# A change to a kernel

A Trainium2 kernel in Tile. Each change is traced through the code before it is run; then its result is given, and at the end why.

## The inputs

The reference program's inputs, by name, type and shape:

~~~text
x: float32 [4, 512, 512]
ctx_1024: float32 [4, 512, 256]
g_xattn: float32 [4]
g_ffn: float32 [4]
L0_xattn_in_proj_w: float32 [512, 256]
L0_xattn_conv_w: float32 [512, 1, 4]
L0_xattn_conv_b: float32 [512]
L0_xattn_x_proj_w: float32 [48, 512]
L0_xattn_dt_proj_w: float32 [512, 16]
L0_xattn_dt_proj_b: float32 [512]
L0_xattn_A_log: float32 [512, 16]
L0_xattn_D: float32 [512]
L0_ffn_w_gate: float32 [512, 2048]
L0_ffn_w_up: float32 [512, 2048]
L0_ffn_w_down: float32 [2048, 512]
L1_xattn_Wq: float32 [128, 256]
L1_xattn_bq: float32 [128]
L1_xattn_Wk: float32 [128, 256]
L1_xattn_bk: float32 [128]
L1_ffn_gate_w: float32 [1408, 512]
L1_ffn_up_w: float32 [1408, 512]
L1_ffn_down_w: float32 [512, 1408]
L1_ffn_gate_s: float32 [1408]
L1_ffn_up_s: float32 [1408]
L1_ffn_down_s: float32 [512]
L2_xattn_in_proj_w: float32 [512, 256]
L2_xattn_conv_w: float32 [512, 4]
L2_xattn_conv_b: float32 [512]
L2_xattn_x_proj_w: float32 [48, 512]
L2_xattn_dt_proj_w: float32 [512, 16]
L2_xattn_dt_proj_b: float32 [512]
L2_xattn_A_log: float32 [512, 16]
L2_xattn_D: float32 [512]
L2_ffn_gate_w: float32 [512, 1536]
L2_ffn_up_w: float32 [512, 1536]
L2_ffn_down_w: float32 [1536, 512]
L2_ffn_gate_scale: float32 [1536]
L2_ffn_up_scale: float32 [1536]
L2_ffn_down_scale: float32 [512]
L3_xattn_Wq: float32 [512, 2048]
L3_xattn_Wk: float32 [256, 2048]
L3_xattn_Wv: float32 [256, 2048]
L3_xattn_Wo: float32 [2048, 512]
L3_xattn_gq: float32 [128]
L3_xattn_gk: float32 [128]
L3_ffn_w1: float32 [2048, 512]
L3_ffn_b1: float32 [2048]
L3_ffn_gamma: float32 [2048]
L3_ffn_beta: float32 [2048]
L3_ffn_w2: float32 [512, 2048]
L3_ffn_b2: float32 [512]
~~~

## The kernel

This version passes the check below.

~~~python
import math
from contextlib import ExitStack, contextmanager
import concourse.bass as bass
import concourse.tile as tile
from concourse import mybir
from concourse._compat import with_exitstack
from concourse.masks import make_identity
F32 = mybir.dt.float32
FR = mybir.dt.float32r
BF = mybir.dt.bfloat16
F8 = mybir.dt.float8e4
I32 = mybir.dt.int32
AF = mybir.ActivationFunctionType
ALU = mybir.AluOpType
AX = mybir.AxisListType
PSUM = bass.MemoryType.PSUM
DRAM = bass.MemoryType.DRAM
ADD, SUB, MUL = ALU.add, ALU.subtract, ALU.mult
B, S, D, CD = 4, 512, 512, 256
NT = S // 128
NST = 16
HEADS = 16
EPS = 1e-5
MAGIC = 1.5 * 2.0**23
LP_K = 0.0052326900274688853004
LP = [
    (1.0093577340282977199, 1.1060625023771559725),
    (-1.4247358406733458876, 2.7021038989313971821),
    (-2.3216866705878227242, 0.4324069044169433609),
    (-0.082251842358894131528, 3.2574691114714844395),
]
PAR_M = {"conv": 0, "cb": 16, "db": 20, "D": 24, "A": 28}
PAR_MW = 92
PAR_BQ, PAR_BK = 184, 185
PAR_G1, PAR_U1 = 186, 197
PAR_G2, PAR_U2 = 208, 220
PAR_GQ, PAR_GK = 232, 233
PAR_W = 234
MARKS = []
@with_exitstack
def tile_flamingo(ctx: ExitStack, tc: tile.TileContext, I, out, phases=None):
    nc = tc.nc
    v, s, g, pe, sy = nc.vector, nc.scalar, nc.gpsimd, nc.tensor, nc.sync
    pool = lambda name, **k: ctx.enter_context(tc.tile_pool(name=name, **k))
    cp = pool("const", bufs=1)
    xp = pool("x", bufs=8)
    xtp = pool("xT", bufs=4)
    wp = pool("w", bufs=7)
    tp = pool("t", bufs=7)
    wrp = pool("wr", bufs=4)
    smp = pool("sm", bufs=6)
    dr = pool("dr", bufs=1, space=DRAM)
    mb_p = pool("mb", bufs=1, space=PSUM)
    banks = {}
    @contextmanager
    def psum(**tags):
        with tc.tile_pool(name=nm("ps"), bufs=1, space=PSUM) as p:
            banks["pool"], banks["tags"] = p, tags
            yield
    def bank(tag, name):
        return banks["pool"].tile([128, 512], F32, tag=tag, name=nm(name), bufs=banks["tags"][tag])
    uid = [0]
    def nm(base):
        uid[0] += 1
        return f"{base}_{uid[0]}"
    def T(p, shape, dt, tag, name=None):
        return p.tile(shape, dt, tag=tag, name=nm(name or tag))
    def mmps(name="mm"):
        return bank("mm", name)
    def accps(name="acc"):
        return bank("acc", name)
    def mbps(name="mb"):
        if "mb" in banks.get("tags", {}):
            return bank("mb", name)
        return T(mb_p, [128, 512], F32, "mb", name)
    def t2():
        return T(tp, [128, 512], F32, "t2")
    def small(n):
        return T(smp, [128, n], F32, "sm")
    def small3(n):
        return T(smp, [128, n], F32, "sm3")
    def mark(label):
        MARKS.append((uid[0], label))
    side, pres = [], []
    credit = [0.0, 0.0]
    RATE = (0.75, 0.25)
    def tick(w):
        for q, r, i in ((side, RATE[0], 0), (pres, RATE[1], 1)):
            credit[i] += w * r
            while q and credit[i] > 0 and not any(k == (*q[0][0], "pre") for k, _ in pres if q is side):
                try:
                    credit[i] -= next(q[0][1])
                except StopIteration:
                    q.pop(0)
            if not q:
                credit[i] = 0.0
    filler = []
    fcredit = [0.0]
    def fill(w):
        if not filler:
            return
        fcredit[0] += w
        while filler and fcredit[0] > 0:
            try:
                fcredit[0] -= next(filler[0])
            except StopIteration:
                filler.pop(0)
    def fill_all():
        while filler:
            list(filler.pop(0))
        fcredit[0] = 0.0
    def finish(key):
        for q in (pres, side):
            while any(k == key for k, _ in q):
                list(q[0][1])
                q.pop(0)
    ident = cp.tile([128, 128], F32, name="ident")
    make_identity(nc, ident)
    ident_b = cp.tile([128, 128], BF, name="ident_b")
    v.tensor_copy(ident_b, ident)
    mhalf = cp.tile([128, 16], F32, name="mhalf")
    g.memset(mhalf, -0.5)
    ones = cp.tile([128, 1], F32, name="ones")
    v.memset(ones, 1.0)
    par = cp.tile([128, PAR_W], F32, name="par")
    sy.dma_start(par, I["par"])
    lpb = cp.tile([128, 4], F32, name="lpb")
    for i in range(4):
        v.memset(lpb[:, i : i + 1], LP[i][0])
    gt = cp.tile([128, 8], F32, name="gt")
    sy.dma_start(gt[:, 0:4], I["g_xattn"].partition_broadcast(128))
    sy.dma_start(gt[:, 4:8], I["g_ffn"].partition_broadcast(128))
    tg = cp.tile([128, 8], F32, name="tg")
    s.activation(tg, gt, AF.Tanh)
    tgh = cp.tile([128, 8], F32, name="tgh")
    v.tensor_scalar(tgh, tg, 0.5, None, op0=MUL)
    nA, cw, cb = [], [], []
    for l in range(2):
        o = l * PAR_MW
        a = cp.tile([128, 64], F32, name=f"nA{l}")
        s.activation(a, par[:, o + PAR_M["A"] : o + PAR_M["A"] + 64], AF.Exp)
        v.tensor_scalar(a, a, -1.0, None, op0=MUL)
        nA.append(a)
        c = cp.tile([128, 20], F32, name=f"cw{l}")
        v.tensor_scalar(c, par[:, o : o + 20], 0.5, None, op0=MUL)
        cw.append(c)
    hg1 = cp.tile([128, 11], F32, name="hg1")
    v.tensor_scalar(hg1, par[:, PAR_G1 : PAR_G1 + 11], 0.5, None, op0=MUL)
    gu1 = cp.tile([128, 11], F32, name="gu1")
    v.tensor_tensor(gu1, hg1, par[:, PAR_U1 : PAR_U1 + 11], op=MUL)
    hg2 = cp.tile([128, 12], F32, name="hg2")
    v.tensor_scalar(hg2, par[:, PAR_G2 : PAR_G2 + 12], 0.5, None, op0=MUL)
    gu2 = cp.tile([128, 12], F32, name="gu2")
    v.tensor_tensor(gu2, hg2, par[:, PAR_U2 : PAR_U2 + 12], op=MUL)
    gqk = cp.tile([128, 1], F32, name="gqk")
    v.scalar_tensor_tensor(
        gqk, par[:, PAR_GQ : PAR_GQ + 1], 1.0 / math.sqrt(128.0), par[:, PAR_GK : PAR_GK + 1], op0=MUL, op1=MUL
    )
    def ds_rep(n, c):
        r = t2()
        sy.dma_start(r, I[n].partition_broadcast(128))
        v.tensor_scalar(r, r, tg[:, c : c + 1], None, op0=MUL)
        return r
    scr = {}
    def dram(key, shape, dt):
        t = dr.tile(shape, dt, name=nm("d" + key), tag=nm("d"))
        return t
    def split(dst, src, raw_in_psum=False, lo_eng=None):
        s.copy(dst[:, 0], src)
        (lo_eng or v).tensor_tensor(dst[:, 1], src, dst[:, 0], op=SUB)
    def unit(kind, i, cols=512, p=None, tag="w"):
        t = T(p or wp, [128, 2, cols], FR, tag)
        key = (kind, i)
        if key not in scr:
            raw = T(wrp, [128, 512], F32, "wr")
            sy.dma_start(raw[:, :cols], I[kind][i])
            split(t, raw[:, :cols], lo_eng=g)
            scr[key] = dram(kind, [128, 2 * cols], F32)
            sy.dma_start(scr[key], t.rearrange("p a c -> p (a c)").bitcast(F32))
        else:
            sy.dma_start(t.rearrange("p a c -> p (a c)").bitcast(F32), scr[key])
        return t
    def unit8(kind, i, pair):
        t = T(wp, [128, 2, 512], FR, "w")
        key = (kind, i)
        if key not in scr:
            for j in range(2):
                raw = T(wrp, [128, 512], F32, "wr")
                sy.dma_start(raw, I[pair[j][0]][pair[j][1]])
                m = t2()
                v.tensor_scalar(m.bitcast(I32), raw.bitcast(I32), 0x7F800000, None, op0=ALU.bitwise_and)
                v.tensor_scalar(m, m, 2.0**-6, 1.5 * 2.0**20, op0=ALU.max, op1=MUL)
                v.tensor_tensor(raw, raw, m, op=ADD)
                v.tensor_tensor(t[:, j], raw, m, op=SUB)
            scr[key] = dram(kind, [128, 1024], F32)
            sy.dma_start(scr[key], t.rearrange("p a c -> p (a c)").bitcast(F32))
        else:
            sy.dma_start(t.rearrange("p a c -> p (a c)").bitcast(F32), scr[key])
        return t
    def unit_dtw(l, p):
        t = T(p, [128, 1, 512], FR, "mt")
        key = ("dtw", l)
        if key not in scr:
            raw = T(wrp, [128, 512], F32, "wr")
            sy.dma_start(raw[:80], I[f"M{l}_dtw"])
            s.copy(t[:80, 0], raw[:80])
            v.tensor_tensor(t[32:48, 0], raw[32:48], t[32:48, 0], op=SUB)
            scr[key] = dram("dtw", [80, 512], F32)
            sy.dma_start(scr[key], t[:80, 0].bitcast(F32))
        else:
            sy.dma_start(t[:80, 0].bitcast(F32), scr[key])
        return t
    def rsqrt(a, n):
        g.tensor_tensor(a, a, mhalf[:, :n], op=ALU.pow)
    def mm3(ps, lh, ll, rh, rl, start, stop):
        pe.matmul(ps, lh, rh, start=start, stop=False)
        pe.matmul(ps, lh, rl, start=False, stop=False)
        pe.matmul(ps, ll, rh, start=False, stop=stop)
    xsc = [dr.tile([128, 512], F32, name=f"xsc{i}", tag=f"xsc{i}") for i in range(16)]
    def load_x(b, first=False):
        xs = []
        for t in range(NT):
            x = T(xp, [128, 512], F32, "x")
            sy.dma_start(x, I["x"][b * NT + t] if first else xsc[b * NT + t])
            xs.append(x)
        return xs
    def store_x(b, xs):
        mark("st")
        for t in range(NT):
            sy.dma_start(xsc[b * NT + t], xs[t])
    def ln_stats(xs, small=small):
        n = len(xs)
        st = small(6 * n)
        mv = small(2 * n)
        for t in range(n):
            v.bn_stats(st[:, 6 * t : 6 * t + 6], xs[t])
            v.bn_aggr(mv[:, 2 * t : 2 * t + 2], st[:, 6 * t : 6 * t + 6])
        rs = small(2 * n)
        mv2 = mv.rearrange("p (t c) -> p t c", c=2)
        v.tensor_scalar(rs[:, :n], mv2[:, :, 1], EPS, None, op0=ADD)
        rsqrt(rs[:, :n], n)
        v.scalar_tensor_tensor(rs[:, n:], mv2[:, :, 0], -1.0, rs[:, :n], op0=MUL, op1=MUL)
        return rs, mv
    def ln(xs):
        rs, _ = ln_stats(xs)
        zs = []
        for t in range(len(xs)):
            z = t2()
            s.activation(z, xs[t], AF.Identity, scale=rs[:, t : t + 1], bias=rs[:, len(xs) + t : len(xs) + t + 1])
            zs.append(z)
        return zs
    def ln_T(xs, ps_of=None):
        zs = ln(xs)
        r = []
        for k in range(4):
            ps = (ps_of or accps)("lnT")
            for t in range(NT):
                pe.transpose(ps[:, t * 128 : t * 128 + 128], zs[t][:, k * 128 : k * 128 + 128], ident)
            u = T(xtp, [128, 2, 512], FR, "xT")
            split(u, ps)
            r.append(u)
            tick(1.5)
        fill(12.5)
        return r
    def down(b, xs, hs, ws, upd):
        for t in range(NT):
            ps = accps("down")
            n = len(hs)
            c = slice(t * 128, t * 128 + 128)
            for i in range(n):
                mm3(ps, hs[i][:, 0, c], hs[i][:, 1, c], ws[i][:, 0], ws[i][:, 1], i == 0, i == n - 1)
            upd(xs[t], ps)
            tick(1.2)
    def down_acc(acc, h, wh, wl, first, last):
        for t in range(NT):
            c = slice(t * 128, t * 128 + 128)
            pe.matmul(acc[t], h[:, 0, c], wh, start=first, stop=False)
            if wl is not None:
                pe.matmul(acc[t], h[:, 0, c], wl, start=False, stop=False)
            pe.matmul(acc[t], h[:, 1, c], wh, start=False, stop=last)
    def upd_tg(col):
        def f(x, ps):
            v.scalar_tensor_tensor(x, ps, col, x, op0=MUL, op1=ADD)
        return f
    def upd_ds(rep):
        def f(x, ps):
            q = t2()
            v.tensor_tensor(q, ps, rep, op=MUL)
            v.tensor_tensor(x, x, q, op=ADD)
        return f
    ysc = {}
    xin = {}
    def mamba_in(l, b):
        mark(f"in{l}{b}")
        cu = [unit("ctxT", 2 * b + k) for k in range(2)]
        iw = [unit(f"M{l}_in", k) for k in range(2)]
        for d in range(4):
            ps = mmps("in")
            c = slice(d * 128, d * 128 + 128)
            for k in range(2):
                mm3(ps, iw[k][:, 0, c], iw[k][:, 1, c], cu[k][:, 0], cu[k][:, 1], k == 0, k == 1)
            x = t2()
            s.copy(x, ps)
            xin[l, b, d] = dram("xin", [128, 512], F32)
            sy.dma_start(xin[l, b, d], x)
    mst = {}
    def mamba_pre(l, b, mp):
        mark(f"pre{l}{b}")
        M = lambda tag, shape=(128, 512), dt=F32: T(mp, list(shape), dt, tag)
        po = l * PAR_MW
        ud = []
        for d in range(4):
            xi = M("mt")
            sy.dma_start(xi, xin[l, b, d])
            cv = mbps(f"cv{l}{b}x")
            s.activation(cv, xi, AF.Identity, scale=cw[l][:, d * 4 + 3 : d * 4 + 4], bias=cw[l][:, 16 + d : 17 + d])
            for j in (1, 2, 3):
                v.scalar_tensor_tensor(
                    cv[:, j:], xi[:, : 512 - j], cw[l][:, d * 4 + 3 - j : d * 4 + 4 - j], cv[:, j:], op0=MUL, op1=ADD
                )
            u = M("mt")
            s.activation(u, cv, AF.Tanh)
            v.scalar_tensor_tensor(u, u, 1.0, cv, op0=ADD, op1=MUL)
            ud.append(dram("u", [128, 512], F32))
            sy.dma_start(ud[d], u)
            yield 2.6
        xw = M("mt")
        sy.dma_start(xw[:, :320], I[f"M{l}_xp"][0])
        xd = mbps("xd")
        for d in range(4):
            u = M("mt")
            sy.dma_start(u, ud[d])
            c = slice(d * 80, d * 80 + 80)
            pe.matmul(xd[:80], xw[:, c], u, start=d == 0, stop=d == 3)
        xf = M("mt")
        s.copy(xf[:80], xd[:80])
        st = M("mt", (128, 512), FR)
        s.copy(st[:80], xd[:80])
        v.tensor_tensor(st[64:80], xd[64:80], st[64:80], op=SUB)
        bcd = dram("bc", [32, 512], F32)
        sy.dma_start(bcd[0:16], xf[16:32])
        sy.dma_start(bcd[16:32], xf[48:64])
        dw = unit_dtw(l, mp)
        ysc[l, b] = [dram("y", [128, 512], F32) for d in range(4)]
        sc = []
        tmp = dram("dtp", [128, 4, 512], F32)
        for d in range(4):
            ps = mbps("dtp")
            pe.matmul(ps, dw[:80, 0, d * 128 : d * 128 + 128], st[:80], start=True, stop=True)
            x = M("mt")
            s.activation(x, ps, AF.Identity, bias=par[:, po + PAR_M["db"] + d : po + PAR_M["db"] + d + 1])
            sy.dma_start(tmp[:, d], x)
        yield 1.0
        for d in range(4):
            dt = M("mt")
            sy.dma_start(dt, tmp[:, d])
            t = M("mt")
            s.activation(t, dt, AF.Abs)
            s.activation(t, t, AF.Exp, scale=-1.0)
            s.activation(dt, dt, AF.Relu)
            ac = M("mt")
            for i in range(4):
                q = mbps(f"sq{l}{b}x")
                s.activation(q, t, AF.Square, bias=lpb[:, i : i + 1])
                v.scalar_tensor_tensor(ac, q, LP[i][1], t if i == 0 else ac, op0=ADD, op1=MUL)
            v.scalar_tensor_tensor(dt, ac, LP_K, dt, op0=MUL, op1=ADD)
            r = [dram("st", [128, 512], F32) for i in range(2)]
            sy.dma_start(r[0], dt)
            u = M("mt")
            sy.dma_start(u, ud[d])
            g.tensor_tensor(dt, dt, u, op=MUL)
            sy.dma_start(r[1], dt)
            g.tensor_scalar(u, u, par[:, po + PAR_M["D"] + d : po + PAR_M["D"] + d + 1], 0.0, op0=MUL, op1=ADD)
            sy.dma_start(ysc[l, b][d], u)
            sc.append(r)
            yield 3.4
        mst[l, b] = bcd, sc
    def mamba_scan(l, b, mp, red):
        mark(f"scan{l}{b}")
        M = lambda tag, shape=(128, 512), dt=F32: T(mp, list(shape), dt, tag)
        bcd, sc = mst[l, b]
        dts, us, ys = [], [], []
        for d in range(4):
            for tag, r, src in (("dt", dts, sc[d][0]), ("du", us, sc[d][1]), ("y", ys, ysc[l, b][d])):
                x = M(tag)
                sy.dma_start(x, src)
                r.append(x)
        for n in range(NST):
            bc = M("bc", (128, 2, 512))
            sy.dma_start(bc, bcd.rearrange("(c n) l -> n c l", c=2)[n].partition_broadcast(128))
            for d in range(4):
                ps = mbps()
                s.activation(ps, dts[d], AF.Exp, scale=nA[l][:, d * 16 + n : d * 16 + n + 1])
                db = T(mp, [128, 512], F32, "db", f"db{l}{b}x")
                g.tensor_tensor(db, us[d], bc[:, 0], op=MUL)
                v.tensor_tensor_scan(ps, ps, db, 0.0, MUL, ADD)
                v.tensor_tensor(db, ps, bc[:, 1], op=MUL)
                red(d).tensor_tensor(ys[d], ys[d], db, op=ADD)
                yield 1.2
        for d in range(4):
            sy.dma_start(ysc[l, b][d], ys[d])
    def xmamba(l, b, xs):
        mark(f"X{l}{b}")
        zs = ln(xs)
        for d in range(4):
            th = t2()
            s.activation(th, zs[d], AF.Tanh, scale=0.5)
            v.scalar_tensor_tensor(zs[d], th, 1.0, zs[d], op0=ADD, op1=MUL)
            y = t2()
            sy.dma_start(y, ysc[l, b][d])
            g.tensor_tensor(zs[d], zs[d], y, op=MUL)
        for t in range(NT):
            ps = mmps("xm")
            for d in range(4):
                pe.transpose(ps[:, d * 128 : d * 128 + 128], zs[d][:, t * 128 : t * 128 + 128], ident)
            col = tgh[:, 2 * l : 2 * l + 1]
            v.scalar_tensor_tensor(xs[t], ps, col, xs[t], op0=MUL, op1=ADD)
        fill(12.5)
    def gate_up(xT, gh, uh, gl=None, ul=None):
        gp = mmps("gate")
        up = mmps("up")
        for ps, wh, wl in ((gp, gh, gl), (up, uh, ul)):
            for k in range(4):
                c = slice(k * 128, k * 128 + 128)
                pe.matmul(ps, wh[:, c], xT[k][:, 0], start=k == 0, stop=False)
                pe.matmul(ps, wh[:, c], xT[k][:, 1], start=False, stop=wl is None and k == 3)
                if wl is not None:
                    pe.matmul(ps, wl[:, c], xT[k][:, 0], start=False, stop=k == 3)
        return gp, up
    def l0f(b, xs):
        mark(f"L0F{b}")
        xT = ln_T(xs, mmps)
        with tc.tile_pool(name=nm("r0"), bufs=4) as rp:
            acc = []
            def masked(c, hf, ha):
                cm = {}
                for i in range(4):
                    for j in range(i + 1, 4):
                        m = rp.tile([128, 512], BF, tag="cm", name=nm("cm"), bufs=7)
                        v.tensor_tensor(m, ha[i], ha[j], op=ALU.is_ge)
                        cm[i, j] = m
                for i, (p1, p2, o2, p3, o3, cmp, thr) in enumerate(
                    (
                        ((0, 1), (0, 2), ADD, (0, 3), ADD, ALU.is_ge, 2.0),
                        ((1, 2), (1, 3), ADD, (0, 1), SUB, ALU.is_ge, 1.0),
                        ((2, 3), (0, 2), SUB, (1, 2), SUB, ALU.is_ge, 0.0),
                        ((0, 3), (1, 3), ADD, (2, 3), ADD, ALU.is_le, 1.0),
                    )
                ):
                    m = rp.tile([128, 512], BF, tag="cm", name=nm("cm"), bufs=7)
                    v.tensor_tensor(m, cm[p1], cm[p2], op=o2)
                    v.tensor_tensor(m, m, cm[p3], op=o3)
                    v.scalar_tensor_tensor(hf[i], m, thr, hf[i], op0=cmp, op1=MUL)
                    u = rp.tile([128, 2, 512], FR, tag="h", name=nm("h"), bufs=3)
                    split(u, hf[i])
                    yield 4 * c + i, u
            todo, ready = [], []
            def step():
                if ready:
                    i, u, w = ready.pop(0)
                    down_acc(acc, u, w[:, 0], w[:, 1], i == 0, i == 15)
                while todo:
                    try:
                        i, u = next(todo[0])
                    except StopIteration:
                        todo.pop(0)
                        continue
                    ready.append((i, u, unit("L0_d", i)))
                    break
            for c in range(4):
                hf, ha = [], []
                for j in range(4):
                    wg = unit("L0_g", 4 * c + j)
                    wu = unit("L0_u", 4 * c + j)
                    gp, up = gate_up(xT, wg[:, 0], wu[:, 0], wg[:, 1], wu[:, 1])
                    h = rp.tile([128, 512], F32, tag="hf", name=nm("hf"), bufs=8)
                    s.activation(h, gp, AF.Tanh, scale=0.5)
                    v.scalar_tensor_tensor(h, h, 1.0, gp, op0=ADD, op1=MUL)
                    v.tensor_tensor(h, up, h, op=MUL)
                    a = rp.tile([128, 512], F32, tag="ha", name=nm("ha"), bufs=4)
                    s.activation(a, h, AF.Abs)
                    hf.append(h)
                    ha.append(a)
                    if c == 1 and j == 0:
                        acc += [accps() for t in range(NT)]
                    step()
                    tick(3.7)
                todo.append(masked(c, hf, ha))
            while todo or ready:
                step()
            for t in range(NT):
                upd_tg(tgh[:, 4:5])(xs[t], acc[t])
    def act_mul(hp, gp, up, hg, gu):
        h = t2()
        s.activation(h, gp, AF.Tanh, scale=hg)
        v.scalar_tensor_tensor(h, h, 1.0, gp, op0=ADD, op1=MUL)
        v.scalar_tensor_tensor(h, up, gu, h, op0=MUL, op1=MUL)
        u = hp.tile([128, 2, 512], FR, tag="h", name=nm("h"), bufs=3)
        split(u, h)
        return u
    def l1f(b, xs):
        mark(f"L1F{b}")
        xT = ln_T(xs)
        rep = ds_rep("L1_ds", 5)
        acc = [accps() for t in range(NT)]
        prev = None
        with tc.tile_pool(name=nm("r1"), bufs=3) as hp:
            for i in range(12):
                if i < 11:
                    wg = unit("L1_g", i)
                    wu = unit("L1_u", i)
                    gp, up = gate_up(xT, wg[:, 0], wu[:, 0], wg[:, 1], wu[:, 1])
                    u = act_mul(hp, gp, up, hg1[:, i : i + 1], gu1[:, i : i + 1])
                if prev is not None:
                    w = unit("L1_d", i - 1)
                    down_acc(acc, prev, w[:, 0], w[:, 1], i == 1, i == 11)
                prev = u
                tick(5.3)
            for t in range(NT):
                upd_ds(rep)(xs[t], acc[t])
    def l2f(b, xs):
        mark(f"L2F{b}")
        xT = ln_T(xs, mmps)
        rep = ds_rep("L2_ds", 6)
        acc = [accps() for t in range(NT)]
        prev = None
        with tc.tile_pool(name=nm("r2"), bufs=3) as hp:
            for i in range(13):
                if i < 12:
                    w = unit8("L2_gu", i, (("L2_g", i), ("L2_u", i)))
                    gp, up = gate_up(xT, w[:, 0], w[:, 1])
                    u = act_mul(hp, gp, up, hg2[:, i : i + 1], gu2[:, i : i + 1])
                if prev is not None:
                    k = i - 1
                    if k % 2 == 0:
                        wd = unit8("L2_d", k, (("L2_d", k), ("L2_d", k + 1)))
                    down_acc(acc, prev, wd[:, k % 2], None, k == 0, k == 11)
                prev = u
                tick(3.0)
            for t in range(NT):
                upd_ds(rep)(xs[t], acc[t])
    def scores(rp, q, k, rq=None):
        pt = []
        for t in range(NT):
            ps = mmps("S")
            c = slice(t * 128, t * 128 + 128)
            mm3(ps, q[:, 0, c], q[:, 1, c], k[:, 0], k[:, 1], True, True)
            mx = small(4)
            v.tensor_reduce(mx[:, 0:1], ps, AX.X, ALU.max)
            r = rq[:, t : t + 1] if rq is not None else 1.0
            v.tensor_scalar(mx[:, 1:2], mx[:, 0:1], r, -1.0, op0=MUL, op1=MUL)
            p = rp.tile([128, 512], F32, tag="P", name=nm("P"), bufs=7)
            s.activation(p, ps, AF.Exp, scale=r, bias=mx[:, 1:2], accum_out=mx[:, 2:3])
            v.reciprocal(mx[:, 3:4], mx[:, 2:3])
            g.tensor_scalar(p, p, mx[:, 3:4], 0.0, op0=MUL, op1=ADD)
            pt.append(p)
        return pt
    def p_T(rp, pt, emit):
        for kt in range(NT):
            ps = accps("pT")
            for t in range(NT):
                pe.transpose(ps[:, t * 128 : t * 128 + 128], pt[t][:, kt * 128 : kt * 128 + 128], ident)
            u = rp.tile([128, 2, 512], FR, tag="pt", name=nm("pt"), bufs=2)
            split(u, ps)
            emit(kt, u)
    asc = {}
    def l1attn(b, rp):
        mark(f"A{b}")
        cu = [unit("ctxT", 2 * b + k) for k in range(2)]
        qk = []
        for j, (n, bc) in enumerate((("q", PAR_BQ), ("k", PAR_BK))):
            w = unit("L1_" + n, 0, cols=256)
            ps = mmps()
            for k in range(2):
                c = slice(k * 128, k * 128 + 128)
                mm3(ps, w[:, 0, c], w[:, 1, c], cu[k][:, 0], cu[k][:, 1], k == 0, k == 1)
            u = rp.tile([128, 2, 512], FR, tag=n, name=nm(n), bufs=2)
            bias = par[:, bc : bc + 1]
            s.activation(u[:, 0], ps, AF.Identity, bias=bias)
            v.scalar_tensor_tensor(u[:, 1], ps, bias, u[:, 0], op0=ADD, op1=SUB)
            qk.append(u)
        def emit(kt, u):
            asc[b, kt] = dram("at", [128, 1024], F32)
            sy.dma_start(asc[b, kt], u.rearrange("p a c -> p (a c)").bitcast(F32))
        p_T(rp, scores(rp, qk[0], qk[1]), emit)
    def l1x(b, xs):
        mark(f"L1x{b}")
        xT = ln_T(xs)
        at = []
        for kt in range(4):
            t = T(wp, [128, 2, 512], FR, "w")
            sy.dma_start(t.rearrange("p a c -> p (a c)").bitcast(F32), asc[b, kt])
            at.append(t)
        acc = [accps() for t in range(NT)]
        for k in range(4):
            down_acc(acc, xT[k], at[k][:, 0], at[k][:, 1], k == 0, k == 3)
        for t in range(NT):
            upd_tg(tg[:, 1:2])(xs[t], acc[t])
    kd, vd = {}, {}
    def kv(b, fp):
        cu = [unit("ctxT", 2 * b + k, p=fp, tag="fc") for k in range(2)]
        for qd in range(4):
            wk = [unit("L3_k", 2 * qd + k, p=fp, tag="fw") for k in range(2)]
            kn = []
            ss = small3(32)
            for kt in range(NT):
                ps = mmps("K")
                c = slice(kt * 128, kt * 128 + 128)
                for k in range(2):
                    mm3(ps, cu[k][:, 0, c], cu[k][:, 1, c], wk[k][:, 0], wk[k][:, 1], k == 0, k == 1)
                n = T(fp, [128, 512], F32, "kn")
                s.copy(n, ps)
                for j in range(4):
                    cj = slice(j * 128, j * 128 + 128)
                    s.activation(ps[:, cj], ps[:, cj], AF.Square, accum_out=ss[:, 4 * kt + j : 4 * kt + j + 1])
                kn.append(n)
                yield 1.3
            v.tensor_scalar(ss[:, 16:], ss[:, :16], 1.0 / 128, EPS, op0=MUL, op1=ADD)
            rsqrt(ss[:, 16:], 16)
            for kt in range(NT):
                n = kn[kt].rearrange("p (j c) -> p j c", j=4)
                r = ss[:, 16 + 4 * kt : 20 + 4 * kt].unsqueeze(2).to_broadcast([128, 4, 128])
                v.tensor_tensor(n, n, r, op=MUL)
            wv = [unit("L3_v", 2 * qd + k, p=fp, tag="fw") for k in range(2)]
            for kt in range(NT):
                ps = mmps("V")
                c = slice(kt * 128, kt * 128 + 128)
                for k in range(2):
                    mm3(ps, cu[k][:, 0, c], cu[k][:, 1, c], wv[k][:, 0], wv[k][:, 1], k == 0, k == 1)
                u = T(fp, [128, 2, 512], FR, "fo")
                split(u, ps)
                vd[b, qd, kt] = dram("v", [128, 1024], F32)
                sy.dma_start(vd[b, qd, kt], u.rearrange("p a c -> p (a c)").bitcast(F32))
                yield 1.3
            for j in range(4):
                ps = mmps("kT")
                for kt in range(NT):
                    pe.transpose(ps[:, kt * 128 : kt * 128 + 128], kn[kt][:, j * 128 : j * 128 + 128], ident)
                u = T(fp, [128, 2, 512], FR, "fo")
                s.activation(u[:, 0], ps, AF.Copy, scale=gqk)
                v.scalar_tensor_tensor(u[:, 1], ps, gqk, u[:, 0], op0=MUL, op1=SUB)
                kd[b, 4 * qd + j] = dram("k", [128, 1024], F32)
                sy.dma_start(kd[b, 4 * qd + j], u.rearrange("p a c -> p (a c)").bitcast(F32))
                yield 0.5
    def l3x(b, xs, xT):
        mark(f"L3x{b}")
        with tc.tile_pool(name=nm("r3"), bufs=2) as rp:
            def spilled(tag, src, bufs):
                u = rp.tile([128, 2, 512], FR, tag=tag, name=nm(tag), bufs=bufs)
                sy.dma_start(u.rearrange("p a c -> p (a c)").bitcast(F32), src)
                return u
            def qk(hd):
                ku = spilled("k", kd[b, hd], 2)
                wq = unit("L3_q", hd)
                ps = mmps("Q")
                for k in range(4):
                    c = slice(k * 128, k * 128 + 128)
                    mm3(ps, wq[:, 0, c], wq[:, 1, c], xT[k][:, 0], xT[k][:, 1], k == 0, k == 3)
                qu = rp.tile([128, 2, 512], FR, tag="q", name=nm("q"), bufs=2)
                split(qu, ps)
                sq = t2()
                s.activation(sq, ps, AF.Square)
                ps2 = accps("sq")
                for t in range(NT):
                    pe.matmul(ps2[:, t : t + 1], sq[:, t * 128 : t * 128 + 128], ones, start=True, stop=True)
                rq = small(4)
                v.tensor_scalar(rq, ps2[:, 0:4], 1.0 / 128, EPS, op0=MUL, op1=ADD)
                rsqrt(rq, 4)
                return qu, ku, rq
            def pv(hd, vs, pt):
                po = bank("po", "po")
                j = hd % 4
                def emit(kt, u):
                    c = slice(j * 128, j * 128 + 128)
                    mm3(po, vs[kt][:, 0, c], vs[kt][:, 1, c], u[:, 0], u[:, 1], kt == 0, kt == 3)
                p_T(rp, pt, emit)
                ou = rp.tile([128, 2, 512], FR, tag="h", name=nm("h"), bufs=5)
                split(ou, po)
                return ou
            vals = lambda qd: [spilled("v", vd[b, qd, kt], 4) for kt in range(NT)]
            nxt = qk(0)
            vs = vals(0)
            pt = scores(rp, *nxt)
            nxt = qk(1)
            outs = []
            for hd in range(HEADS):
                outs.append(pv(hd, vs, pt))
                tick(2.5)
                if hd < HEADS - 1:
                    pt = scores(rp, *nxt)
                if hd < HEADS - 2:
                    nxt = qk(hd + 2)
                tick(2.5)
                if hd % 4 == 3:
                    if hd < HEADS - 1:
                        vs = vals(hd // 4 + 1)
                    ws = [unit("L3_o", hd - 3 + j) for j in range(4)]
                    down(b, xs, outs, ws, upd_tg(tg[:, 3:4]))
                    outs = []
    bl = {}
    def l3f_prep(mp):
        mark("w3")
        def raw2(n, i):
            r = T(mp, [128, 2, 512], F32, "bc")
            for j in range(2):
                sy.dma_start(r[:, j], I["L3_" + n][i + j])
            return r
        for n in ("w1", "w2"):
            sm = T(cp, [128, 8], F32, "sum" + n)
            for i in range(8):
                raw = raw2(n, 2 * i)
                s.activation(raw, raw, AF.Abs, accum_out=sm[:, i : i + 1])
                yield 0.3
            tot = T(cp, [128, 4], F32, "tot" + n)
            v.tensor_reduce(tot[:, 0:1], sm, AX.X, ADD)
            g.partition_all_reduce(tot[:, 1:2], tot[:, 0:1], channels=128, reduce_op=bass.bass_isa.ReduceOp.add)
            v.tensor_scalar(tot[:, 2:3], tot[:, 1:2], 1.0 / (2048 * 512), EPS, op0=MUL, op1=ALU.max)
            v.reciprocal(tot[:, 3:4], tot[:, 2:3])
            bl[n, "mean"] = tot[:, 2:3]
            for u in range(4):
                q = T(mp, [128, 4, 512], F8, "mt")
                for i in range(2):
                    raw = raw2(n, 4 * u + 2 * i)
                    v.tensor_scalar(raw, raw, tot[:, 3:4], 1.0, op0=MUL, op1=ALU.min)
                    v.tensor_scalar(raw, raw, -1.0, MAGIC, op0=ALU.max, op1=ADD)
                    v.tensor_scalar(q[:, 2 * i : 2 * i + 2], raw, -MAGIC, None, op0=ADD, saturate=False)
                    yield 2.0
                bl[n, u] = dram("q" + n, [128, 2048], F8)
                sy.dma_start(bl[n, u], q.rearrange("p a c -> p (a c)"))
    def act_quant_scale(x, n, apply_abs_in, out_sc, wmean):
        v.tensor_scalar(out_sc[:, 2:3], apply_abs_in, EPS, None, op0=ALU.max)
        v.reciprocal(out_sc[:, 3:4], out_sc[:, 2:3])
        v.tensor_scalar(out_sc[:, 0:1], out_sc[:, 3:4], 127.0, None, op0=MUL)
        v.scalar_tensor_tensor(out_sc[:, 1:2], out_sc[:, 2:3], 1.0 / 127.0, wmean, op0=MUL, op1=MUL)
    def l3f_weights(lp):
        ws = {}
        for n in ("w1", "w2"):
            for u in range(4):
                t = lp.tile([128, 4, 512], F8, name=f"q{n}{u}", bufs=1)
                sy.dma_start(t.rearrange("p a c -> p (a c)"), bl[n, u])
                ws[n, u] = t
        return ws
    def l3f(b, lp, ws, ps_of=mbps):
        mark(f"L3F{b}")
        def rep(n, f, w=1024):
            r = lp.tile([128, 1024], F32, tag="rep", name=nm("rep"), bufs=2)
            sy.dma_start(r[:, :w], I["L3_" + n][w * f : w * f + w].partition_broadcast(128))
            return r[:, :w]
        def turned(x, pool_tag, bufs):
            pb = ps_of("pb").bitcast(BF)[:, :512]
            for k in range(4):
                pe.transpose(pb[:, k * 128 : k * 128 + 128], x[:, k * 128 : k * 128 + 128], ident_b)
            r = lp.tile([128, 512], BF, tag=pool_tag, name=nm(pool_tag), bufs=bufs)
            s.copy(r, pb)
            return r
        for t in range(NT):
            x = T(xp, [128, 512], F32, "x")
            sy.dma_start(x, xsc[b * NT + t])
            rs, _ = ln_stats([x], small3)
            y = T(lp, [128, 2048], F32, "Y")
            z = y[:, 0:512]
            s.activation(z, x, AF.Identity, scale=rs[:, 0:1], bias=rs[:, 1:2])
            sc = small3(8)
            v.tensor_reduce(sc[:, 4:5], z, AX.X, ALU.max, apply_absolute_value=True)
            act_quant_scale(z, 512, sc[:, 4:5], sc, bl["w1", "mean"])
            v.tensor_scalar(z, z, sc[:, 0:1], MAGIC, op0=MUL, op1=ADD)
            zb = T(lp, [128, 512], BF, "q16")
            v.tensor_scalar(zb, z, -MAGIC, 127.0, op0=ADD, op1=ALU.min)
            xq = turned(zb, "yT", 4)
            yield 2.5
            for f in range(4):
                c = slice(f * 512, f * 512 + 512)
                if f % 2 == 0:
                    b1r = rep("b1", f // 2)
                ps = ps_of("l1")
                for k in range(4):
                    pe.matmul(ps, xq[:, k * 128 : k * 128 + 128], ws["w1", k][:, f], start=k == 0, stop=k == 3)
                r = slice(f % 2 * 512, f % 2 * 512 + 512)
                v.scalar_tensor_tensor(y[:, c], ps, sc[:, 1:2], b1r[:, r], op0=MUL, op1=ADD)
                yield 0.7
            s.activation(y, y, AF.Gelu)
            st = small3(24)
            for f in range(4):
                v.bn_stats(st[:, 6 * f : 6 * f + 6], y[:, f * 512 : f * 512 + 512])
            m2 = small3(8)
            v.bn_aggr(m2[:, 0:2], st)
            v.tensor_scalar(m2[:, 2:3], m2[:, 1:2], EPS, None, op0=ADD)
            rsqrt(m2[:, 2:3], 1)
            v.scalar_tensor_tensor(m2[:, 3:4], m2[:, 0:1], -1.0, m2[:, 2:3], op0=MUL, op1=MUL)
            yield 2.7
            for f in range(2):
                c = slice(f * 1024, f * 1024 + 1024)
                s.activation(y[:, c], y[:, c], AF.Identity, scale=m2[:, 2:3], bias=m2[:, 3:4])
                g.tensor_tensor(y[:, c], y[:, c], rep("gamma", f), op=MUL)
                g.tensor_tensor(y[:, c], y[:, c], rep("beta", f), op=ADD)
            s2 = small3(8)
            for f in range(2):
                v.tensor_reduce(
                    s2[:, 5 + f : 6 + f], y[:, f * 1024 : f * 1024 + 1024], AX.X, ALU.max, apply_absolute_value=True
                )
            v.tensor_tensor(s2[:, 4:5], s2[:, 5:6], s2[:, 6:7], op=ALU.max)
            act_quant_scale(y, 2048, s2[:, 4:5], s2, bl["w2", "mean"])
            yield 2.7
            yqs = []
            for f in range(4):
                c = slice(f * 512, f * 512 + 512)
                v.tensor_scalar(y[:, c], y[:, c], s2[:, 0:1], MAGIC, op0=MUL, op1=ADD)
                qb = T(lp, [128, 512], BF, "q16")
                v.tensor_scalar(qb, y[:, c], -MAGIC, 127.0, op0=ADD, op1=ALU.min)
                yqs.append(turned(qb, "yT", 4))
                yield 0.7
            ps = ps_of("l2")
            for f in range(4):
                for k in range(4):
                    i = 4 * f + k
                    pe.matmul(
                        ps, yqs[f][:, k * 128 : k * 128 + 128], ws["w2", f][:, k], start=i == 0, stop=i == 15
                    )
            o = y[:, 0:512]
            v.scalar_tensor_tensor(o, ps, s2[:, 1:2], rep("b2", 0, 512), op0=MUL, op1=ADD)
            v.scalar_tensor_tensor(x, o, tg[:, 7:8], x, op0=MUL, op1=ADD)
            sy.dma_start(out[b * NT + t], x)
            yield 1.4
    P = phases or "full"
    mctx = ExitStack()
    mp = mctx.enter_context(tc.tile_pool(name="m", bufs=4))
    mbufs = {"bc": 2, "mt": 4, "db": 3, "fc": 2, "fw": 2, "kn": 4, "fo": 2}
    _T = T
    def T(p, shape, dt, tag, name=None):
        if tag in mbufs:
            return p.tile(shape, dt, tag=tag, name=nm(name or tag), bufs=mbufs[tag])
        return _T(p, shape, dt, tag, name)
    on_g = lambda d: g
    on_both = lambda d: v if d % 2 else g
    def f01(b):
        with tc.tile_pool(name=nm("f"), bufs=2) as fp, psum(mm=3, acc=4):
            filler.append(kv(b, fp))
            xs = load_x(b, True)
            xmamba(0, b, xs)
            l0f(b, xs)
            l1x(b, xs)
            l1f(b, xs)
            store_x(b, xs)
            fill_all()
    def f23(b):
        xs = load_x(b)
        with psum(mm=3, acc=4):
            xmamba(1, b, xs)
            l2f(b, xs)
            xT = ln_T(xs)
        with psum(mm=4, acc=2, po=1):
            l3x(b, xs, xT)
        store_x(b, xs)
    if P == "full":
        order = ((0, 1), (1, 0), (0, 2), (1, 1), (0, 3), (1, 2), (1, 3))
        with psum(mm=2, acc=2, mb=3):
            mamba_in(0, 0)
            list(mamba_pre(0, 0, mp))
            list(mamba_scan(0, 0, mp, on_both))
            for l, b in order:
                mamba_in(l, b)
            for l in range(2):
                unit_dtw(l, mp)
            list(mamba_pre(0, 1, mp))
            with tc.tile_pool(name="ra", bufs=2) as rp:
                for b in range(B):
                    l1attn(b, rp)
        for l, b in order:
            side.append(((l, b), mamba_scan(l, b, mp, on_g)))
            if (l, b) != (0, 1):
                pres.append(((l, b, "pre"), mamba_pre(l, b, mp)))
        side.append((("w3",), l3f_prep(mp)))
        f01(0)
        finish((0, 1))
        finish((1, 0, "pre"))
        f01(1)
        finish((1, 0))
        finish((0, 2, "pre"))
        f23(0)
        finish((0, 2))
        finish((1, 1, "pre"))
        f01(2)
        finish((1, 1))
        finish((0, 3, "pre"))
        f23(1)
        finish((0, 3))
        finish((1, 2, "pre"))
        f01(3)
        finish((1, 2))
        finish((1, 3, "pre"))
        f23(2)
        finish((1, 3))
        finish(("w3",))
        mctx.close()
        with tc.tile_pool(name="l3f", bufs=2) as lp:
            ws3 = l3f_weights(lp)
            for b in range(3):
                side.append(((b,), l3f(b, lp, ws3)))
            f23(3)
            finish((2,))
            with psum(t=7):
                list(l3f(3, lp, ws3, lambda n: bank("t", n)))
    else:
        xs = load_x(0, True)
        A, Bk = dict(mm=2, acc=4), dict(mm=3, acc=2, po=1)
        for ph in P.split(","):
            if ph == "m0":
                with psum(**A):
                    mamba_in(0, 0)
                    list(mamba_pre(0, 0, mp)), list(mamba_scan(0, 0, mp, on_both))
                    xmamba(0, 0, xs)
            elif ph == "m2":
                with psum(**A):
                    mamba_in(1, 0)
                    list(mamba_pre(1, 0, mp)), list(mamba_scan(1, 0, mp, on_g))
                    xmamba(1, 0, xs)
            elif ph == "l0f":
                with psum(**A):
                    l0f(0, xs)
            elif ph == "l1x":
                with tc.tile_pool(name="ra", bufs=2) as rp, psum(mm=3, acc=3):
                    l1attn(0, rp)
                with psum(**A):
                    l1x(0, xs)
            elif ph == "l1f":
                with psum(**A):
                    l1f(0, xs)
            elif ph == "l2f":
                with psum(**A):
                    l2f(0, xs)
            elif ph == "l3x":
                with tc.tile_pool(name=nm("f"), bufs=2) as fp, psum(**A):
                    list(kv(0, fp))
                    xT = ln_T(xs)
                with psum(**Bk):
                    l3x(0, xs, xT)
            elif ph == "l3f":
                store_x(0, xs)
                list(l3f_prep(mp))
                mctx.close()
                with tc.tile_pool(name="l3f", bufs=2) as lp, psum(t=7):
                    list(l3f(0, lp, l3f_weights(lp), lambda n: bank("t", n)))
        if "l3f" not in P:
            for t in range(NT):
                sy.dma_start(out[t], xs[t])
            mctx.close()
def _layout(i):
    import numpy as np
    o = {}
    o["x"] = i["x"].reshape(16, 128, 512)
    o["ctxT"] = i["ctx_1024"].transpose(0, 2, 1).reshape(8, 128, 512)
    o["g_xattn"] = i["g_xattn"]
    o["g_ffn"] = i["g_ffn"]
    col = lambda a: a.reshape(-1, 128).T
    cols = []
    for l, p in ((0, "L0_xattn_"), (1, "L2_xattn_")):
        o[f"M{l}_in"] = i[p + "in_proj_w"].T.reshape(2, 128, 512)
        xw = i[p + "x_proj_w"]
        xw = np.concatenate([xw[0:16], xw[16:32], xw[0:16], xw[32:48], xw[0:16]], 0).T
        o[f"M{l}_xp"] = xw.reshape(4, 128, 80).transpose(1, 0, 2).reshape(1, 128, 320)
        dw = np.zeros((80, 512), np.float32)
        for r in (0, 32, 64):
            dw[r : r + 16] = i[p + "dt_proj_w"].T
        o[f"M{l}_dtw"] = dw
        cols.append(i[p + "conv_w"].reshape(4, 128, 4).transpose(1, 0, 2).reshape(128, 16))
        cols += [col(i[p + "conv_b"]), col(i[p + "dt_proj_b"]), col(i[p + "D"])]
        cols.append(i[p + "A_log"].reshape(4, 128, 16).transpose(1, 0, 2).reshape(128, 64))
    cols += [col(i["L1_xattn_bq"]), col(i["L1_xattn_bk"])]
    cols += [col(i["L1_ffn_gate_s"]), col(i["L1_ffn_up_s"])]
    cols += [col(i["L2_ffn_gate_scale"]), col(i["L2_ffn_up_scale"])]
    cols += [col(i["L3_xattn_gq"]), col(i["L3_xattn_gk"])]
    o["par"] = np.concatenate(cols, 1)
    assert o["par"].shape == (128, PAR_W)
    def kblk(w):
        K, N = w.shape
        return w.reshape(K // 128, 128, N // 128, 128).transpose(2, 1, 0, 3).reshape(N // 128, 128, K)
    def quad(w):
        return w.reshape(512, 4, 128, 4).transpose(0, 1, 3, 2).reshape(512, 2048)
    o["L0_g"] = kblk(quad(i["L0_ffn_w_gate"]))
    o["L0_u"] = kblk(quad(i["L0_ffn_w_up"]))
    o["L0_d"] = i["L0_ffn_w_down"].reshape(4, 128, 4, 512).transpose(0, 2, 1, 3).reshape(16, 128, 512)
    o["L1_q"] = kblk(i["L1_xattn_Wq"].T)
    o["L1_k"] = kblk(i["L1_xattn_Wk"].T)
    o["L1_g"] = kblk(i["L1_ffn_gate_w"].T)
    o["L1_u"] = kblk(i["L1_ffn_up_w"].T)
    o["L1_d"] = i["L1_ffn_down_w"].T.reshape(11, 128, 512)
    o["L1_ds"] = i["L1_ffn_down_s"]
    o["L2_g"] = kblk(i["L2_ffn_gate_w"])
    o["L2_u"] = kblk(i["L2_ffn_up_w"])
    o["L2_d"] = i["L2_ffn_down_w"].reshape(12, 128, 512)
    o["L2_ds"] = i["L2_ffn_down_scale"]
    o["L3_q"] = kblk(i["L3_xattn_Wq"])
    for n in "kv":
        o["L3_" + n] = i["L3_xattn_W" + n].reshape(2, 128, 4, 512).transpose(2, 0, 1, 3).reshape(8, 128, 512)
    o["L3_o"] = i["L3_xattn_Wo"].reshape(16, 128, 512)
    o["L3_w1"] = i["L3_ffn_w1"].T.reshape(4, 128, 4, 512).transpose(0, 2, 1, 3).reshape(16, 128, 512)
    o["L3_w2"] = i["L3_ffn_w2"].T.reshape(16, 128, 512)
    for n in ("b1", "gamma", "beta", "b2"):
        o["L3_" + n] = i["L3_ffn_" + n]
    return {k: np.ascontiguousarray(a) for k, a in o.items()}
def build(arrays, phases=None):
    import concourse.bacc as bacc
    nc = bacc.Bacc("TRN2", target_bir_lowering=False, num_devices=1)
    ins = {
        k: nc.dram_tensor(f"in_{k}_dram", a.shape, mybir.dt.from_np(a.dtype), kind="ExternalInput").ap()
        for k, a in arrays.items()
    }
    out = nc.dram_tensor("out_0_dram", (16, 128, 512), F32, kind="ExternalOutput").ap()
    with tile.TileContext(nc) as tc:
        tile_flamingo(tc, ins, out, phases)
    return nc
def kernel(**inputs):
    import numpy as np
    from concourse.bass_utils import run_bass_kernel_spmd
    arrays = _layout({k: np.asarray(a) for k, a in inputs.items()})
    nc = build(arrays)
    r = run_bass_kernel_spmd(nc, [{f"in_{k}_dram": a for k, a in arrays.items()}], core_ids=[0])
    return r.results[0]["out_0_dram"].reshape(B, S, D)
~~~

## The check

Each version is built for the chip and then run in the instruction-level simulator with its race detector on. The run must end, and the outputs must be finite and agree with the reference within bounds. A version can fail by a data race, a semaphore race, a deadlock, NaN or inf, wrong values, a read of memory that it has not written, or a refusal by the build. The simulator fills memory that was never written with NaN and refuses most reads of bytes that still belong to an earlier tile. Tile gives a tile its slot at its first write; tiles of one tag take their slots in the order in which the code first writes them, while other ready work may be reordered; a deadlock over slots is found when the kernel is built.

## Change 1, to the kernel above

~~~diff
--- before.py
+++ after.py
@@ -47,7 +47,6 @@
     xtp = pool("xT", bufs=4)
     wp = pool("w", bufs=7)
     tp = pool("t", bufs=7)
-    wrp = pool("wr", bufs=4)
     smp = pool("sm", bufs=6)
     dr = pool("dr", bufs=1, space=DRAM)
     mb_p = pool("mb", bufs=1, space=PSUM)
@@ -740,33 +739,44 @@
                 sy.dma_start(t.rearrange("p a c -> p (a c)"), bl[n, u])
                 ws[n, u] = t
         return ws
-    def l3f(b, lp, ws, ps_of=mbps):
+    def l3f(b, lp, ws, ps_of=mbps, tail=False):
         mark(f"L3F{b}")
+        nbuf = {"rep": 3, "Y": 2, "q16": 2, "qT": 1, "yT": 4}
+        if tail:
+            nbuf = {"rep": 1, "Y": 3, "q16": 4, "qT": 2, "yT": 8}
+        def L(tag, shape, dt):
+            return lp.tile(shape, dt, tag=tag, name=nm(tag), bufs=nbuf[tag])
+        kept = {}
         def rep(n, f, w=1024):
-            r = lp.tile([128, 1024], F32, tag="rep", name=nm("rep"), bufs=2)
+            if (n, f) in kept:
+                return kept[n, f]
+            tag = f"rep{n}{f}" if tail else "rep"
+            r = lp.tile([128, 1024], F32, tag=tag, name=nm("rep"), bufs=nbuf["rep"])
             sy.dma_start(r[:, :w], I["L3_" + n][w * f : w * f + w].partition_broadcast(128))
+            if tail:
+                kept[n, f] = r[:, :w]
             return r[:, :w]
-        def turned(x, pool_tag, bufs):
+        def turned(x, tag):
             pb = ps_of("pb").bitcast(BF)[:, :512]
             for k in range(4):
                 pe.transpose(pb[:, k * 128 : k * 128 + 128], x[:, k * 128 : k * 128 + 128], ident_b)
-            r = lp.tile([128, 512], BF, tag=pool_tag, name=nm(pool_tag), bufs=bufs)
+            r = L(tag, [128, 512], BF)
             s.copy(r, pb)
             return r
         for t in range(NT):
             x = T(xp, [128, 512], F32, "x")
             sy.dma_start(x, xsc[b * NT + t])
             rs, _ = ln_stats([x], small3)
-            y = T(lp, [128, 2048], F32, "Y")
+            y = L("Y", [128, 2048], F32)
             z = y[:, 0:512]
             s.activation(z, x, AF.Identity, scale=rs[:, 0:1], bias=rs[:, 1:2])
             sc = small3(8)
             v.tensor_reduce(sc[:, 4:5], z, AX.X, ALU.max, apply_absolute_value=True)
             act_quant_scale(z, 512, sc[:, 4:5], sc, bl["w1", "mean"])
             v.tensor_scalar(z, z, sc[:, 0:1], MAGIC, op0=MUL, op1=ADD)
-            zb = T(lp, [128, 512], BF, "q16")
+            zb = L("q16", [128, 512], BF)
             v.tensor_scalar(zb, z, -MAGIC, 127.0, op0=ADD, op1=ALU.min)
-            xq = turned(zb, "yT", 4)
+            xq = turned(zb, "qT")
             yield 2.5
             for f in range(4):
                 c = slice(f * 512, f * 512 + 512)
@@ -801,21 +811,18 @@
             v.tensor_tensor(s2[:, 4:5], s2[:, 5:6], s2[:, 6:7], op=ALU.max)
             act_quant_scale(y, 2048, s2[:, 4:5], s2, bl["w2", "mean"])
             yield 2.7
-            yqs = []
+            ps = None
             for f in range(4):
                 c = slice(f * 512, f * 512 + 512)
                 v.tensor_scalar(y[:, c], y[:, c], s2[:, 0:1], MAGIC, op0=MUL, op1=ADD)
-                qb = T(lp, [128, 512], BF, "q16")
+                qb = L("q16", [128, 512], BF)
                 v.tensor_scalar(qb, y[:, c], -MAGIC, 127.0, op0=ADD, op1=ALU.min)
-                yqs.append(turned(qb, "yT", 4))
-                yield 0.7
-            ps = ps_of("l2")
-            for f in range(4):
+                yq = turned(qb, "yT")
+                ps = ps or ps_of("l2")
                 for k in range(4):
                     i = 4 * f + k
-                    pe.matmul(
-                        ps, yqs[f][:, k * 128 : k * 128 + 128], ws["w2", f][:, k], start=i == 0, stop=i == 15
-                    )
+                    pe.matmul(ps, yq[:, k * 128 : k * 128 + 128], ws["w2", f][:, k], start=i == 0, stop=i == 15)
+                yield 0.7
             o = y[:, 0:512]
             v.scalar_tensor_tensor(o, ps, s2[:, 1:2], rep("b2", 0, 512), op0=MUL, op1=ADD)
             v.scalar_tensor_tensor(x, o, tg[:, 7:8], x, op0=MUL, op1=ADD)
@@ -823,6 +830,7 @@
             yield 1.4
     P = phases or "full"
     mctx = ExitStack()
+    wrp = mctx.enter_context(tc.tile_pool(name="wr", bufs=4))
     mp = mctx.enter_context(tc.tile_pool(name="m", bufs=4))
     mbufs = {"bc": 2, "mt": 4, "db": 3, "fc": 2, "fw": 2, "kn": 4, "fo": 2}
     _T = T
@@ -898,8 +906,8 @@
                 side.append(((b,), l3f(b, lp, ws3)))
             f23(3)
             finish((2,))
-            with psum(t=7):
-                list(l3f(3, lp, ws3, lambda n: bank("t", n)))
+            with psum(t=7), tc.tile_pool(name="tail", bufs=2) as tp2:
+                list(l3f(3, tp2, ws3, lambda n: bank("t", n), True))
     else:
         xs = load_x(0, True)
         A, Bk = dict(mm=2, acc=4), dict(mm=3, acc=2, po=1)
@@ -939,7 +947,7 @@
                 list(l3f_prep(mp))
                 mctx.close()
                 with tc.tile_pool(name="l3f", bufs=2) as lp, psum(t=7):
-                    list(l3f(0, lp, l3f_weights(lp), lambda n: bank("t", n)))
+                    list(l3f(0, lp, l3f_weights(lp), lambda n: bank("t", n), True))
         if "l3f" not in P:
             for t in range(NT):
                 sy.dma_start(out[t], xs[t])
~~~

### Trace

1. The hunks, in order.
   - Hunk 1 removes pool `wr` (4 slots of 2 KiB) from the `ctx` stack.
   - Hunk 2 gives `l3f` a `tail` flag, per-tag counts `nbuf`, a helper `L`, and a cache `kept` for `rep`. Tag `rep` goes from 2 to 3 slots, or to one slot for each name and half in the tail.
   - In the same hunk, `turned` takes only a tag, and `xq` moves from tag `yT` to the new tag `qT`.
   - Hunk 3 drops the list `yqs`. The second product's PSUM tile `ps = ps or ps_of("l2")` is now taken inside the `f` loop, with the matmuls interleaved with `turned`.
   - Hunk 4 opens `wr` on `mctx`, before `m`.
   - Hunk 5 runs batch 3 with its own pool `tail` under `psum(t=7)`, with `tail=True`.
   - Hunk 6 passes `True` in the phase path, which a full run does not use.

2. Pool `wr`: is it used before it opens or after it closes? `unit`, `unit8` and `unit_dtw` read `wrp` only when called, and the first call is `mamba_in(0, 0)`, after the `enter_context` line. `mctx.close()` runs just before `l3f_weights`. After it, `f23(3)` calls `unit8("L2_gu", i, ...)`, `unit8("L2_d", k, ...)`, `unit("L3_q", hd)` and `unit("L3_o", ...)`. `f23(0)` already put all those keys in `scr`, so each call takes the `else` branch and only loads from DRAM. `ds_rep` uses `t2()`. The `wr` pool is not touched after closing. `m` was entered later than `wr`, so the two close in stack order.

3. SBUF space per partition while `f23(3)` runs with `lp` open.
   - Pool `lp` before: rep 2×4096, Y 2×8192, q16 2×1024, yT 4×1024 and weights 8×2048, which is 8192+16384+2048+4096+16384 = 47104 bytes.
   - Pool `lp` after: 12288+16384+2048+1024+4096+16384 = 52224 bytes, so 5120 more.
   - `wr` returns 4×2048 = 8192 bytes at that point. The net is 3072 bytes less than the passing version, so the peak with `r3` fits.
   - In earlier phases `wr` and `m` are both open as before, so the sum is unchanged.

4. Space in the tail. `r3` is closed there. Pool `tail` takes seven rep tags (b1 0 and 1, gamma 0 and 1, beta 0 and 1, b2 0) at 4096 = 28672, Y 3×8192 = 24576, q16 4096, qT 2048 and yT 8192, so 67584 bytes. `r3` held k 8192, q 8192, P 14336, pt 8192, h 20480 and v 16384 = 75776 bytes. The tail is smaller than what fitted beside `lp`, so it closes.

5. The cache `kept`: is any cached tile evicted or overwritten? In the tail each tag `f"rep{n}{f}"` is allocated once and never again, because the second `rep(n, f)` returns `kept[n, f]`. `b1r[:, r]` and the gamma and beta operands are only read. For `b2` the DMA writes 512 columns, and the cached view is `r[:, :512]`, so unwritten columns are never read. Outside the tail nothing is stored in `kept`, and the three slots rotate as usual.

6. Tag `qT` with one slot: does token tile t=1 block? `xq` is read by the 16 matmuls of the `w1` loop, all before the next `turned(zb, "qT")`. Its last reader precedes the next writer and depends on nothing later. The `yT` tiles are each read by four matmuls right after being written, so four slots suffice.

7. The second product's arithmetic. For f=0, k=0 the index is i=0 with `start=True`; for f=3, k=3 it is i=15 with `stop=True`. Between these, `pe.transpose` writes other PSUM tiles. The Trainium skill's PSUM page says a bf16 transpose clears the written-bits of its own bank. Would that clear the sum's bits? Only if `pb` shared the bank. Two live tiles have separate banks, so the values hold whenever enough banks exist. That makes the number of banks the next question.

8. Bank count in the tail. `lambda n: bank("t", n)` draws from seven slots. `ps` holds one for four rounds of `turned`, and each `pb` needs one more. Two live tiles out of seven is fine.

9. Bank count for batches 0 to 2. These generators are `l3f(b, lp, ws3)`, so `ps_of=mbps`. `mbps` tests `if "mb" in banks.get("tags", {})`. During `f23(3)` the tags are `psum(mm=3, acc=4)` and then `psum(mm=4, acc=2, po=1)`. Neither names `mb`. During `finish((2,))`, `banks["tags"]` is still the last of those. So every call goes to `T(mb_p, [128, 512], F32, "mb", name)`. `mb_p` is `pool("mb", bufs=1, space=PSUM)`, and `mbufs` has no entry for `mb`. There is exactly one slot.

10. The passing order over that one slot: `pb` is written by four transposes, read by `s.copy(r, pb)` and released. That happened four times, and only then was `l2` first written, filled by 16 matmuls, read by the `scalar_tensor_tensor` into `o`, and released. No two `mb` tiles were ever live at once.

11. The new order for batch 0, t=0.
    - f=0: `pb0` takes the slot at its first transpose, `s.copy` reads it, and it is released. Then `ps` (`l2`) takes the slot at matmul i=0, and i=1..3 follow.
    - f=1: `turned(qb, "yT")` calls `mbps("pb")`. This `pb1` needs the `mb` slot at its first transpose. The slot belongs to `ps`.
    - `ps` is released only after its last accessors: matmuls i=4..15 and `v.scalar_tensor_tensor(o, ps, s2[:, 1:2], ...)`.
    - Matmul i=4 reads `yq` of f=1, which `s.copy(r, pb)` writes from `pb1`, which waits for the slot.
    The cycle is `pb1` slot → release of `ps` → matmul i=4 → copy of `pb1` → transpose into `pb1`.

12. Can another order escape it? Could `pb1` be first written before `ps`? Tiles of one tag are first written in code order, and `ps` (matmul i=0) precedes `pb1`. Even in the reverse order, `pb2` and `pb3` would meet the same held slot. Could a bank of another tag serve? `mm`, `acc` and `po` are separate tags, and the one-slot pool cannot grow. The `yield 0.7` only changes which surrounding work is traced, not this cycle.

13. Is this code reached? `side.append(((b,), l3f(b, lp, ws3)))` for b=0..2 is advanced by `tick` in `f23(3)` and completed by `finish((2,))`, so it is traced on every build. The test `ps or ps_of("l2")` relies on a tile's truth value, which the printed lines do not define. With an ordinary object it reuses `ps`, and the cycle stands.

14. Weighing. The `wr` move, the space sums, the `rep` cache and the tail pool all close. One fault remains, certain on every schedule: the accumulating `l2` tile holds the only `mb` bank while the next `pb` needs it. Slots are resolved when the kernel is built, so the forecast is a deadlock reported by the build, before any simulation.

Verdict before the run: it deadlocks (chance of passing: 3 in 100).

### Result

The version deadlocked.

~~~text
DeadlockException: Deadlock detected!
Tile rep_7094_27363 (needed by I-27364, InstDMACopy from kernel.py::755) is waiting for a slot of tag 'rep' of pool 'l3f' (bufs=3); all of that tag's slots are held by rep_7049_27111, rep_7070_27216, rep_7078_27265.
Tile q16_7046_27098 (needed by I-27099, InstTensorScalarPtr from kernel.py::819) is waiting for a slot of tag 'q16' of pool 'l3f' (bufs=2); all of that tag's slots are held by q16_7040_27070, q16_7043_27084.
Tile pb_7041_27072 (needed by I-27073, InstMatmult from kernel.py::762) is waiting for a slot of tag 'mb' of pool 'mb' (bufs=1); all of that tag's slots are held by l2_7033_27027.
Tile x_7879_30789 (needed by I-30790, InstDMACopy from kernel.py::768) is waiting for a slot of tag 'x' of pool 'x' (bufs=8); all of that tag's slots are held by x_6980_26795, x_7055_27151, x_7130_27555, x_7275_28144, x_7410_28733, x_7544_29308, x_7697_29961, x_7825_30520.
If the tiles on a line above must be live at the same time, raise bufs= for their tag or give some of them another tag.
  line 1024, in kernel: nc = build(arrays)
  line 1017, in build: with tile.TileContext(nc) as tc:
~~~

## Trying a fix

Steps 9 to 11 found this fault: `pb_7041_27072` waits for the one slot of tag `mb`, held by `l2_7033_27027`. The waits on `q16`, `rep` and `x` back up behind it. Outside the tail, `l2` must come after all four `turned` calls.

~~~diff
--- before.py
+++ after.py
@@ -812,5 +812,5 @@
             act_quant_scale(y, 2048, s2[:, 4:5], s2, bl["w2", "mean"])
             yield 2.7
-            ps = None
+            ps, yqs = None, []
             for f in range(4):
                 c = slice(f * 512, f * 512 + 512)
@@ -818,9 +818,13 @@
                 qb = L("q16", [128, 512], BF)
                 v.tensor_scalar(qb, y[:, c], -MAGIC, 127.0, op0=ADD, op1=ALU.min)
-                yq = turned(qb, "yT")
-                ps = ps or ps_of("l2")
-                for k in range(4):
-                    i = 4 * f + k
-                    pe.matmul(ps, yq[:, k * 128 : k * 128 + 128], ws["w2", f][:, k], start=i == 0, stop=i == 15)
+                yqs.append(turned(qb, "yT"))
+                if tail or f == 3:
+                    ps = ps or ps_of("l2")
+                    for h in (f,) if tail else range(4):
+                        for k in range(4):
+                            i = 4 * h + k
+                            pe.matmul(
+                                ps, yqs[h][:, k * 128 : k * 128 + 128], ws["w2", h][:, k], start=i == 0, stop=i == 15
+                            )
                 yield 0.7
             o = y[:, 0:512]
~~~

Outside the tail each `pb` is copied and released before `l2` is written, so one `mb` bank suffices, and four `yT` slots hold the four kept tiles. The tail keeps its interleaving over seven banks. No space is added. The evacuation of `l2` now follows a yield, but nothing else traced there uses `mb`. The remaining risk is a hidden fault in the tail pool or in tag `qT`, neither yet simulated. Chance of passing: 90 in 100.

The patched version passed the check.

The run confirms that keeping the four results until the last `turned` cures the fault for batches 0 to 2, and that tag `qT` and the tail pool hold in the full build; the patched version was not run on a chip. The patch gives up the interleaving of `turned` with the second product in those batches and keeps it in the tail. The `l3f` phase path takes the same tail branch but was not run.

## Why change 1 failed

The rule comes from the slot counts in the code together with the message: a tile that stays open as a sum cannot share a one-slot tag with a tile that is first written while the sum is open and produces its later operands. Before the change, `ps_of("l2")` came only after all four `turned` calls, and the list `yqs` with the four `yT` slots carried their results across, so no two tiles of `mb` had to be live together.

On a chip. The build stops while the instructions are being ordered, so no program exists and nothing reaches a chip.

The trace in hindsight. The forecast was right. Step 11 decided it, after step 9 had established that `mbps` yields one slot. Step 13 says the code is "traced on every build"; for batches 0 to 2 it is traced only when `P == "full"`, and the `l3f` phase passes `bank("t", n)` with seven slots instead. Step 13 also leaned on a guess about a tile's truth value. The result supports reuse: a fresh tile per round would have let the first `l2` go after matmul i=3, yet it is still held. The sums in steps 3 and 4 recount correctly (47104, 52224, 67584 and 75776 bytes). The patched version keeps the `wr` move, the `rep` cache and the tail pool, so those doubts are settled for this check. It also keeps the interleaved order in the tail, which bears out step 7 and the conclusion of step 8 that the tail does not deadlock. Step 8 counts one round too many: `ps` is first written after the first `turned`, so it holds its slot across three rounds, not four.

To carry over. When a change interleaves an accumulation with the steps that produce its operands, count the slots of the PSUM tag that both draw from, for every function passed as the allocator. Where the rest of an open sum depends on a new tile of the sum's own tag, that tag needs at least two slots.
